# A change to a kernel

A Trainium2 kernel in raw Bass. Each change is traced through the code before it is run; then its result is given, and at the end why.

## The reference

~~~python
import numpy as np
import jax
import jax.numpy as jnp
def _softmax(x, axis=-1):
    return jax.nn.softmax(x, axis=axis)
def _gelu(x):
    return jax.nn.gelu(x, approximate=True)
def _silu(x):
    return jax.nn.silu(x)
def _sigmoid(x):
    return jax.nn.sigmoid(x)
def _layernorm(x, axis=-1, eps=1e-05):
    m = jnp.mean(x, axis=axis, keepdims=True)
    v = jnp.var(x, axis=axis, keepdims=True)
    return (x - m) / jnp.sqrt(v + eps)
def _scatter_add(tgt, idx, src, axis=0):
    return tgt.at[idx].add(src)
def _segment_sum(src, seg, n):
    return jax.ops.segment_sum(src, seg, n)
kernel_name = 'mk_cond_resid_d1_seqx_r4_586c96'
def setup_inputs(seed: int=0):
    np.random.seed(seed)
    _w = jnp.asarray
    def _rec_inputs():
        import jax
        import jax.numpy as jnp
        _rk = jax.random.key(seed)
        x = -0.0003929 + 0.9999 * jax.random.normal(jax.random.fold_in(_rk, 1), (128, 64, 1024), jnp.float32)
        _lenS = 64 - jax.random.randint(jax.random.fold_in(_rk, 7), (128,), 0, max(1, 64 // 4) + 1, jnp.int32)
        _lenS2 = 64 - jax.random.randint(jax.random.fold_in(_rk, 8), (128,), 0, max(1, 64 // 4) + 1, jnp.int32)
        cond_512 = 0.00782532 + 1.00527 * jax.random.normal(jax.random.fold_in(_rk, 11), (128, 128), jnp.float32)
        return (x, cond_512)
    x, cond_512 = _rec_inputs()
    def _L0_cond_setup():
        import jax, jax.numpy as jnp
        from jax import lax
        import numpy as np
        CIN, COUT, K, STYLE_DIM = (64, 64, 3, 128)
        N_LAYERS = 4
        TYPES = ('same', 'upsample', 'same', 'downsample')
        SCALE = 1.0 / float(np.sqrt(CIN * K ** 2))
        EPS = 1e-08
        _BK = np.array([1.0, 3.0, 3.0, 1.0], dtype=np.float32)
        BLUR_K = _BK / _BK.sum()
        def _blur(x, kern, pad):
            B, C, _ = x.shape
            xp = jnp.pad(x, ((0, 0), (0, 0), (pad[0], pad[1])))
            w = jnp.broadcast_to(kern.astype(x.dtype)[None, None, :], (C, 1, kern.shape[0]))
            return lax.conv_general_dilated(xp, w, (1,), 'VALID', feature_group_count=C, dimension_numbers=('NCH', 'OIH', 'NCH'))
        def _conv_same(x, w):
            p = (K - 1) // 2
            return lax.conv_general_dilated(x[None], w, (1,), [(p, p)], dimension_numbers=('NCH', 'OIH', 'NCH'))[0]
        def _conv_down(x, w):
            return lax.conv_general_dilated(x[None], w, (2,), 'VALID', dimension_numbers=('NCH', 'OIH', 'NCH'))[0]
        def _conv_up(x, w_t):
            return lax.conv_transpose(x[None], w_t, (2,), 'VALID', dimension_numbers=('NCH', 'IOH', 'NCH'), transpose_kernel=True)[0]
        def _layer(x, style, w, b, mw, mb, typ):
            s = style @ mw.T + mb
            weight = SCALE * w * s[:, None, :, None]
            demod = lax.rsqrt(jnp.sum(weight * weight, axis=(2, 3)) + EPS)
            weight = weight * demod[:, :, None, None]
            blur_k = jnp.asarray(BLUR_K)
            if typ == 'same':
                out = jax.vmap(_conv_same)(x, weight) + b[None, :, None]
            elif typ == 'upsample':
                out = jax.vmap(_conv_up)(x, weight.transpose(0, 2, 1, 3)) + b[None, :, None]
                out = _blur(out, 2.0 * blur_k, (1, 1))
            elif typ == 'downsample':
                xb = _blur(x, blur_k, (2, 2))
                out = jax.vmap(_conv_down)(xb, weight) + b[None, :, None]
            else:
                raise NotImplementedError(typ)
            return out
        key = jax.random.key(seed)
        ks = jax.random.split(key, 6)
        B, L = (16, 1024)
        return {'x': jax.random.normal(ks[0], (B, CIN, L), dtype=jnp.float32), 'style': jax.random.normal(ks[1], (B, STYLE_DIM), dtype=jnp.float32), 'weights': jax.random.normal(ks[2], (N_LAYERS, COUT, CIN, K), dtype=jnp.float32), 'biases': jax.random.normal(ks[3], (N_LAYERS, COUT), dtype=jnp.float32) * 0.1, 'mod_w': jax.random.normal(ks[4], (N_LAYERS, CIN, STYLE_DIM), dtype=jnp.float32) / np.sqrt(STYLE_DIM), 'mod_b': 1.0 + 0.1 * jax.random.normal(ks[5], (N_LAYERS, CIN), dtype=jnp.float32)}
    _L0_cond_all = _L0_cond_setup()
    _L0_cond_in = {k: v for k, v in _L0_cond_all.items() if k in ('weights', 'biases', 'mod_w', 'mod_b')}
    del _L0_cond_all
    return {'x': x, 'cond_512': cond_512, 'L0_cond_weights': _L0_cond_in['weights'], 'L0_cond_biases': _L0_cond_in['biases'], 'L0_cond_mod_w': _L0_cond_in['mod_w'], 'L0_cond_mod_b': _L0_cond_in['mod_b']}
def reference(x, cond_512, L0_cond_weights, L0_cond_biases, L0_cond_mod_w, L0_cond_mod_b):
    import jax
    import jax.numpy as jnp
    def _L0_cond_ref(x, style, weights, biases, mod_w, mod_b):
        import jax, jax.numpy as jnp
        from jax import lax
        import numpy as np
        CIN, COUT, K, STYLE_DIM = (64, 64, 3, 128)
        N_LAYERS = 4
        TYPES = ('same', 'upsample', 'same', 'downsample')
        SCALE = 1.0 / float(np.sqrt(CIN * K ** 2))
        EPS = 1e-08
        _BK = np.array([1.0, 3.0, 3.0, 1.0], dtype=np.float32)
        BLUR_K = _BK / _BK.sum()
        def _blur(x, kern, pad):
            B, C, _ = x.shape
            xp = jnp.pad(x, ((0, 0), (0, 0), (pad[0], pad[1])))
            w = jnp.broadcast_to(kern.astype(x.dtype)[None, None, :], (C, 1, kern.shape[0]))
            return lax.conv_general_dilated(xp, w, (1,), 'VALID', feature_group_count=C, dimension_numbers=('NCH', 'OIH', 'NCH'))
        def _conv_same(x, w):
            p = (K - 1) // 2
            return lax.conv_general_dilated(x[None], w, (1,), [(p, p)], dimension_numbers=('NCH', 'OIH', 'NCH'))[0]
        def _conv_down(x, w):
            return lax.conv_general_dilated(x[None], w, (2,), 'VALID', dimension_numbers=('NCH', 'OIH', 'NCH'))[0]
        def _conv_up(x, w_t):
            return lax.conv_transpose(x[None], w_t, (2,), 'VALID', dimension_numbers=('NCH', 'IOH', 'NCH'), transpose_kernel=True)[0]
        def _layer(x, style, w, b, mw, mb, typ):
            s = style @ mw.T + mb
            weight = SCALE * w * s[:, None, :, None]
            demod = lax.rsqrt(jnp.sum(weight * weight, axis=(2, 3)) + EPS)
            weight = weight * demod[:, :, None, None]
            blur_k = jnp.asarray(BLUR_K)
            if typ == 'same':
                out = jax.vmap(_conv_same)(x, weight) + b[None, :, None]
            elif typ == 'upsample':
                out = jax.vmap(_conv_up)(x, weight.transpose(0, 2, 1, 3)) + b[None, :, None]
                out = _blur(out, 2.0 * blur_k, (1, 1))
            elif typ == 'downsample':
                xb = _blur(x, blur_k, (2, 2))
                out = jax.vmap(_conv_down)(xb, weight) + b[None, :, None]
            else:
                raise NotImplementedError(typ)
            return out
        out = x
        for i, typ in enumerate(TYPES):
            out = _layer(out, style, weights[i], biases[i], mod_w[i], mod_b[i], typ)
        return out
    x = x + _L0_cond_ref(x, cond_512, L0_cond_weights, L0_cond_biases, L0_cond_mod_w, L0_cond_mod_b)
    return x
_drawn_inputs = setup_inputs
def setup_inputs(seed=0):
    import zlib
    import numpy as np
    out = dict(_drawn_inputs(seed))
    spreads = {}
    factors = {}
    for name, (base, spread) in spreads.items():
        noise = np.random.default_rng([zlib.crc32(name.encode()), seed]).standard_normal(out[name].shape)
        drawn = base * np.exp(spread * noise) if base else spread * noise
        out[name] = jnp.asarray(drawn.astype(out[name].dtype))
    for name, factor in factors.items():
        out[name] = (out[name] * factor).astype(out[name].dtype)
    return out
~~~

## The kernel

This version passes the check below. Parts that the changes do not touch are left out, as marked.

~~~python
from contextlib import ExitStack
import concourse.bass as bass
from concourse import mybir
ALU = mybir.AluOpType
ACT = mybir.ActivationFunctionType
F32 = mybir.dt.float32
F32R = mybir.dt.float32r
B = 128
C = 64
NG = 4
NGR = B // NG
NC = NG * C
Q = 2
NQ = B // Q
L2 = 512
HW = L2 // 2 + 2
XW = 3 * HW
CHUNKS = [(0, 32), (32, 32), (64, 32), (96, 32)]
EC = 32
XR = 3
XH = 2
TR = 3
NP = 4
ND = 2
P2, P3 = 3, 2
EPS = 1e-8 * (C * 9)
PROLOGUE = [(0, 0), (0, 1), (0, 2), (0, 3), (0, 4), (0, 5), (0, 6), (1, 0), (1, 1)]
FIRST = [[(1, 2), (1, 3)], [(1, 4), (1, 5), (1, 6)], [(2, 0), (2, 1)], [(2, 2), (2, 3)]]
SLOTS = [[(2, 0), (2, 1)], [(1, 4), (1, 5), (1, 6)], [(2, 2)], [(2, 3)]]
def units_of(b):
    g, i = divmod(b, NG)
    return [(g + d, u) for d, u in (SLOTS if g else FIRST)[i] if g + d < NGR]
ORDER = PROLOGUE + [x for b in range(B) for x in units_of(b)]
PLACE = {x: n for n, x in enumerate(ORDER)}
def build(nc, xin, xe, cw, a2, b1, q3, ed, wt, mwt, bb, st, eye, out, oe):
    with ExitStack() as ctx:
        def sb(name, shape, dt=F32):
            return ctx.enter_context(nc.sbuf_tensor(name, shape, dt))
        def sem(name):
            return ctx.enter_context(nc.semaphore(name))
        X = sb("X", [128, XR, Q, XW])
        xh = sb("xh", [128, XH, Q, XW], F32R)
        xl = sb("xl", [128, XH, Q, XW], F32R)
        M = sb("M", [128, 2, 256])
        T = sb("T", [128, TR, Q, L2])
        Wf = sb("Wf", [128, 2, 5, 128])
        W = sb("W", [128, 2, 5, 2, 2, 2, 128], F32R)
        Vf = sb("Vf", [128, 3, 128])
        V = sb("V", [128, 2, 2, 2, 2, 128], F32R)
# ... lines 50 to 59 left out
        ID = sb("ID", [128, 2, 128])
# ... lines 61 to 69 left out
        E = sb("E", [128, 4, 3, 128])
        BB = sb("BB", [128, 2, 4])
        EYE = sb("EYE", [128, C])
        S = sb("S", [128, 4, B])
        AA = sb("AA", [128, 4, B])
        DD = sb("DD", [128, 4, B])
        RR = sb("RR", [128, 4, B])
# ... lines 77 to 84 left out
        cv = sb("cv", [128, B])
        one = sb("one", [128, 1])
        A2f = sb("A2f", [128, 512])
        Cf = sb("Cf", [128, 4, 128])
        XE = sb("XE", [128, B, 9])
        EP = sb("EP", [128, B, 4])
        ZE = sb("ZE", [128, EC, 8])
        Y = sb("Y", [128, EC, 14])
        U = sb("U", [128, EC, 12])
        HH = sb("HH", [128, EC, 12])
        b1s = sb("b1s", [128, 14, C])
        Tw = T[0:64].rearrange("p s q k -> p (s q k)")
        WT = Tw[:, 0:768].rearrange("p (l t m) -> p l t m", l=4, t=3)
        SQ = Tw[:, 768:2304].rearrange("p (l t m) -> p l t m", l=4, t=3)
        flat = lambda t, a, e: t[:].rearrange("p a b -> p (a b)")[:, a:e]
        flat3 = lambda t, a, e: t[:].rearrange("p a v b -> p (a v b)")[:, a:e]
        MW = flat3(Gf, 0, 512).rearrange("p (l m) -> p l m", l=4)
        ST = flat3(Gf, 512, 512 + B)
        b1p = flat3(Wf, 0, 14 * C)
        b1w = flat(b1s, 0, 14 * C)
        XS = flat(b1s, 0, 9 * EC).rearrange("p (b n) -> p b n", n=9)
        XB = flat(b1s, 9 * EC, 18 * EC).rearrange("p (b n) -> p b n", n=9)
        Y1 = flat(AA, 0, 13 * EC).rearrange("p (b n) -> p b n", n=13)
        Y2 = flat(RR, 0, 12 * EC).rearrange("p (b n) -> p b n", n=12)
        def psum(name):
            return ctx.enter_context(nc.psum_tensor(name, [128, 512], F32))
# ... lines 111 to 127 left out
        s_a2, s_cl, s_b1d = sem("a2l"), sem("cl"), sem("b1d")
        s_pp, s_ch, s_one, s_ms, s_sq, s_ss, s_sc, s_k0, s_b1, s_bs = (
            sem(n) for n in ("pp", "ch", "one", "ms", "sq", "ss", "sc", "k0", "b1", "bs"))
        SC_S, SC_SQ2, SC_A2, SC_D32, SC_A, SC_K1, SC_D, SC_K2, SC_K3, SC_CV = range(1, 11)
        K_A2, K_C, K_B1, K_B1D = 1, 2, 3, 4
        r32 = lambda ap: ap.bitcast(F32)
        def bc(ap, n):
            return ap.unsqueeze(2).to_broadcast([ap.shape[0], ap.shape[1], n])
        def bc2(ap, n):
            return ap.rearrange("p (a b) -> p a b", a=2).unsqueeze(2).to_broadcast([ap.shape[0], 2, n * C, 2])
        def split_mm(eng, o, wh_, wl_, rh, rl, first, last):
            eng.matmul(o, wh_, rh, start=first, stop=False)
            eng.matmul(o, wh_, rl, start=False, stop=False)
            return eng.matmul(o, wl_, rh, start=False, stop=last)
        def lone_mm(eng, o, wh_, wl_, r, first, last):
            eng.matmul(o, wh_, r, start=first, stop=False)
            return eng.matmul(o, wl_, r, start=False, stop=last)
        def lone_low(eng, h, f):
            return eng.tensor_tensor(h, f, r32(h), ALU.subtract)
# ... lines 147 to 166 left out
            def load(n):
                if n >= XR:
                    sp.wait_ge(s_xl, n - XR + 1)
                sp.dma_start(X[:, n % XR, :, 0:2 * HW], xin[n * Q:(n + 1) * Q].rearrange("b p k -> p b k")
                             ).then_inc(s_x[n % XR], 16)
            def store(n):
                sp.wait_ge(s_tf if n % 2 else s_td, Q * (n // 2 + 1))
                sp.dma_start(out[n * Q:(n + 1) * Q].rearrange("b p k -> p b k"), T[:, n % TR]
                             ).then_inc(s_st[n % TR], 16)
            def cross(g, part):
                w = r32(W[:, g % 2])
                a, e = (0, 2) if part == 0 else (2, 5)
                f = min(e, 4)
                sp.wait_ge(s_wh, 2 * g + part + 1)
                sp.wait_ge(s_wl, 2 * g + part + 1)
                sp.dma_start(w[hi, a:e, :, :, 1], w[lo, a:e, :, :, 0]).then_inc(s_w[g % 2], 16)
                sp.dma_start(w[lo, a + 1:f + 1, :, :, 1], w[hi, a:f, :, :, 0]).then_inc(s_w[g % 2], 16)
            def cross_sums(g):
                w, v = r32(W[:, g % 2]), r32(V[:, g % 2])
                sp.wait_ge(s_vh, 2 * g + 2)
                sp.wait_ge(s_vl, 2 * g + 2)
                sp.dma_start(v[hi, :, :, 1], v[lo, :, :, 0]).then_inc(s_v[g % 2], 16)
                sp.dma_start(v[lo, 0, :, 1], w[hi, 0, :, 1, 0]).then_inc(s_v[g % 2], 16)
                sp.dma_start(v[lo, 1, :, 1], r32(Vx[hi])).then_inc(s_v[g % 2], 16)
# ... lines 191 to 218 left out
        def _(pe):
# ... lines 220 to 229 left out
                def part(o, blocks, x):
                    for j, v in enumerate(blocks):
                        w = [(W[:, g % 2, v, t, i // 2] if v < 5 else V[:, g % 2, v - 5, t]
                              ).rearrange("p r (o b) -> p (r o) b", b=2)[:, :, i % 2] for t in range(2)]
                        m = split_mm(pe, o, w[0], w[1], *[t[:, n % XH, q, x + j:x + j + o.shape[1]] for t in (xh, xl)],
                                     j == 0, j == len(blocks) - 1)
                    return m
# ... lines 237 to 256 left out
                def a_(o, p, d, first, last):
                    w = [t[:, 256 * p + 128 * d:256 * p + 128 * d + 128] for t in (A2h, A2l)]
                    if p == 0:
                        return split_mm(pe, o, *w, Q3h[:, :, 0], Q3l[:], first, last)
                    return lone_mm(pe, o, *w, Q3h[:, :, 1], first, last)
                def b_(o, v, p, first, last):
                    if p < 2:
                        w = [t[:, 2 * v - p + 1].rearrange("p r i -> p (r i)") for t in (B1h, B1l)]
                        return split_mm(pe, o, *w, Q2h[:, :, p], Q2l[:, :, p], first, last)
                    w = [t[:, v - 1].rearrange("p r i -> p (r i)") for t in (B1dh, B1dl)]
                    return lone_mm(pe, o, *w, Q2h[:, :, 2], first, last)
                def c_(o, v, p, first, last):
                    d = v - p
                    if p < 3:
                        return split_mm(pe, o, Ch[:, d, :], Cl[:, d, :], Gh[:, :, p], Gl[:, :, p], first, last)
                    return lone_mm(pe, o, Ch[:, 2 + d, :], Cl[:, 2 + d, :], Gh[:, :, 3], first, last)
# ... lines 273 to 310 left out
                m.then_inc(s_c, 1)
            def edge(c, k):
                n = CHUNKS[c][1]
                pe.wait_ge(s_ed, 5 * c + k + 1)
                if k == 0:
                    for t in range(3):
                        m = pe.matmul(pe_[:, 0:7 * n], E[:, 0, t, :], XS[:, 0:n, t:t + 7], start=t == 0, stop=t == 2)
                elif k == 1:
                    pe.matmul(pe_[:, 0:7 * n], E[:, 1, 0, :], ZE[:, 0:n, 1:8], start=True, stop=False)
                    pe.matmul(pe_[:, 0:7 * n], E[:, 1, 2, :], ZE[:, 0:n, 0:7], start=False, stop=True)
                    m = pe.matmul(pe_[:, 7 * n:13 * n], E[:, 1, 1, :], ZE[:, 0:n, 1:7], start=True, stop=True)
                elif k == 2:
                    for t in range(3):
                        m = pe.matmul(pe_[:, 0:10 * n], E[:, 2, t, :], U[:, 0:n, t:t + 10], start=t == 0, stop=t == 2)
                else:
                    for t in range(3):
                        m = pe.matmul(pe_[:, 0:4 * n], E[:, 3, t, :], XB[:, 0:n, t:t + 7:2], start=t == 0, stop=t == 2)
                m.then_inc(s_e, 1)
            for n in ("mwt", "st"):
                pe.wait_ge(s_in[n], 16)
            for l in range(4):
                m = pe.matmul(ps[:, l * 128:l * 128 + 128], MW[:, l, :], ST, start=True, stop=True)
            m.then_inc(s_pp, 1)
            def energy(l):
                at = (0, 1, P2, P3)[l]
                o = pe_[:, 0:128] if l == 2 else ps[:, at * 128:at * 128 + 128]
                for t in range(3):
                    m = pe.matmul(o, SQ[:, l, t], tmp[0:64, at, :], start=t == 0, stop=t == 2)
                return m
            pe.wait_ge(s_sq, 1)
            pe.wait_ge(s_sc, SC_SQ2)
            energy(2).then_inc(s_pp, 1)
            pe.wait_ge(s_sq, 2)
            pe.wait_ge(s_ss, 1)
            for l in (0, 1, 3):
                m = energy(l)
            m.then_inc(s_pp, 1)
            pe.wait_ge(s_a2, 1)
            for x in PROLOGUE[:2]:
                unit(*x)
            pe.wait_ge(s_b1, 1)
            for x in PROLOGUE[2:4]:
                unit(*x)
            pe.wait_ge(s_in["ed"], 16)
            pe.wait_ge(s_sc, SC_K1)
            for t in range(3):
                m = pe.matmul(pe_[0:64, 0:128], E[0:64, 1, t, 0:64], tmp[0:64, 0, :], start=t == 0, stop=t == 2)
            m.then_inc(s_pp, 1)
            pe.wait_ge(s_cl, 1)
            for x in PROLOGUE[4:9]:
                unit(*x)
            def constant(l, k, at):
                pe.wait_ge(s_sc, at)
                for t in range(3):
                    m = pe.matmul(pe_[0:64, 0:128], WT[:, l, t], tmp[0:64, k, :], start=t == 0, stop=t == 2)
                m.then_inc(s_pp, 1)
            constant(2, 1, SC_K2)
            for b in range(B):
                for x in units_of(b):
                    unit(*x)
                if b and divmod(b - 1, NG) in edge_at:
                    edge(*edge_at[divmod(b - 1, NG)])
                conv(b)
                if b == 0:
                    constant(3, 3, SC_K3)
        @block.scalar
        def _(act):
            for n, dst, src in (("st", ST, st), ("wt", WT, wt.rearrange("p (l t m) -> p l t m", l=4, t=3)),
                                ("a2", A2f[:], a2), ("cw", Cf[:], cw.rearrange("p (d m) -> p d m", d=4)),
                                ("ed", E[:], ed.rearrange("p (l t m) -> p l t m", l=4, t=3))):
                act.dma_start(dst, src).then_inc(s_in[n], 16)
            def x_high(n):
                if n % 2:
                    act.wait_ge(s_ab, n + 1)
                else:
                    act.wait_ge(s_x[n % XR], 16 * (n // XR + 1))
                if n >= XH:
                    act.wait_ge(s_o, Q * (n - XH + 1))
                w = XW if n % 2 else 2 * HW
                act.copy(xh[:, n % XH, :, 0:w], X[:, n % XR, :, 0:w]).then_inc(s_xh, 1)
            def m_out(b):
                k = b // NG * 2 + b % Q
                act.wait_ge(s_mm, k + 1)
                if k >= 2:
                    act.wait_ge(s_tf, k - 1)
                act.activation(M[:, k % 2, :], pm[:, 0:256], ACT.Identity,
                               bias=cv[:, b:b + 1], scale=DD[:, P3, b:b + 1]).then_inc(s_m, 1)
            def sums_high(g):
                act.wait_ge(s_vf, g + 1)
                if g >= 2:
                    act.wait_ge(s_o, NG * (g - 1))
                act.copy(V[:, g % 2, :, 0, 0], Vf[:, 0:3:2]).then_inc(s_vh, 1)
                if g:
                    act.wait_ge(s_v[(g - 1) % 2], 16 * 3 * ((g - 1) // 2 + 1))
                act.copy(Vx[:, 0], Vf[:, 1]).then_inc(s_vh, 1)
            def t_out(b):
                n = b // Q
                act.wait_ge(s_o, b + 1)
                if b % Q == 0 and n >= TR:
                    act.wait_ge(s_st[n % TR], 16 * (n // TR))
                act.activation(T[:, n % TR, b % Q], po[b % 2][:, :], ACT.Identity,
                               bias=cv[:, b:b + 1], scale=DD[:, P3, b:b + 1]).then_inc(s_td, 1)
            def q3_high(g):
                act.wait_ge(s_q3f, g + 1)
                if g:
                    act.wait_ge(s_c, cnt(g - 1, 1))
                act.copy(Q3h[:], Q3f[:]).then_inc(s_q3h, 1)
            def high(g, u):
                act.wait_ge(s_ce, cnt(g, u))
                if u < 2:
                    v = slice(0, 2) if u == 0 else slice(2, 3)
                    if g:
                        act.wait_ge(s_c, cnt(g - 1, 3))
                    act.copy(Q2h[:, :, v], Q2f[:, :, v]).then_inc(s_q2h, 1)
                elif u < 4:
                    v = slice(0, 2) if u == 2 else slice(2, 4)
                    if g:
                        act.wait_ge(s_c, cnt(g - 1, 6))
                    act.copy(Gh[:, :, v], Gf[:, :, v]).then_inc(s_gh, 1)
                else:
                    v = slice(0, 2) if u == 4 else slice(2, 5)
                    if g >= 2:
                        act.wait_ge(s_o, NG * (g - 1))
                    act.copy(W[:, g % 2, v, 0, :, 0].rearrange("p v a m -> p a v m"), Wf[:, :, v]).then_inc(s_wh, 1)
            act.wait_ge(s_one, 1)
            act.activation(one[:], one[:], ACT.Sqrt)
            act.wait_ge(s_in["wt"], 16)
            twice = lambda l: WT[:, l].unsqueeze(2).to_broadcast([64, 3, 2, C])
            pairs = lambda l: SQ[:, l].rearrange("p t (d m) -> p t d m", d=2)
            act.activation(pairs(2), twice(2), ACT.Square).then_inc(s_sq, 1)
            act.wait_ge(s_in["a2"], 16)
            act.copy(A2h[:], A2f[:]).then_inc(s_k0, 1)
            for l in (0, 1):
                act.activation(pairs(l), twice(l), ACT.Square)
            act.activation(pairs(3), twice(3), ACT.Square).then_inc(s_sq, 1)
            act.wait_ge(s_sc, SC_S)
            act.activation(tmp[:, 0:3], S[:, 0:3], ACT.Square).then_inc(s_ss, 1)
            act.wait_ge(s_sc, SC_A2)
            act.activation(RR[:, P2, :], AA[:, P2, :], ACT.Sqrt).then_inc(s_ss, 1)
            act.wait_ge(s_in["cw"], 16)
            act.copy(Ch[:], Cf[:]).then_inc(s_k0, 1)
            q3_high(0)
            act.wait_ge(s_sc, SC_A)
            act.activation(RR[:, 0:3, :], AA[:, 0:3, :], ACT.Sqrt).then_inc(s_ss, 1)
            act.wait_ge(s_bs, 6)
            act.copy(B1h[:, :, 0, :], b1s[:, 0:11:2, :])
            act.copy(B1h[:, :, 1, :], b1s[:, 2:13:2, :]).then_inc(s_k0, 1)
            high(0, 0)
            high(0, 1)
            for r in range(2):
                p = slice(64 * r, 64 * r + 64)
                for h in range(2):
                    a = 2 + 2 * h + r
                    act.copy(B1dh[p, 0:2, h, :], b1s[p, a:a + 5:4, :])
                m = act.copy(B1dh[p, 2, :, :], b1s[p, 10 + r, :].unsqueeze(1).to_broadcast([64, 2, C]))
            m.then_inc(s_k0, 1)
            x_high(0)
            high(0, 2)
            high(0, 3)
            q3_high(1)
            high(0, 4)
            high(0, 6)
            high(1, 0)
            high(1, 1)
            sums_high(0)
            for b in range(B):
                g, i = divmod(b, NG)
                if b == 1:
                    act.wait_ge(s_sc, SC_CV)
                if b and b % NG in (1, 2):
                    t_out(b - 1)
                if b and b % Q == 0 and b // Q + 1 < NQ:
                    x_high(b // Q + 1)
                for x in units_of(b):
                    if x[1] != 5:
                        high(*x)
                    if x[1] == 6:
                        sums_high(x[0])
                if b == 0:
                    q3_high(2)
                    x_high(1)
                if i >= 2:
                    m_out(b)
                if i == 1 and g + 3 < NGR:
                    q3_high(g + 3)
        @block.gpsimd
        def _(pool):
            pool.memset(one[:], 1.0).then_inc(s_one, 1)
            pool.memset(b1w[:, 0:2 * C], 0.0)
            pool.memset(b1w[:, 6 * C:14 * C], 0.0)
            pool.memset(b1p, 0.0).then_inc(s_ms, 1)
            for d in range(2):
                pool.memset(r32(W[lo, d, 0, :, :, 1]), 0.0)
            for t in (ZE, Y, U, HH):
                m = pool.memset(t[:], 0.0)
            m.then_inc(s_ms, 1)
            pool.wait_ge(s_ms, 2)
            def x_parts(n):
                pool.wait_ge(s_x[n % XR], 16 * (n // XR + 1))
                x = X[:, n % XR]
                pool.tensor_tensor(x[:, :, 2 * HW:3 * HW], x[:, :, 1:HW + 1], x[:, :, HW:2 * HW], ALU.subtract
                                   ).then_inc(s_ab, 1)
                pool.wait_ge(s_ab, n)
                pool.tensor_tensor(x[:, :, 0:HW], x[:, :, 0:HW], x[:, :, HW:2 * HW], ALU.subtract).then_inc(s_ab, 1)
            def q3_full(g):
                if g:
                    pool.wait_ge(s_q3h, g)
                    pool.wait_ge(s_q3l, 2 * g)
                for a in range(2):
                    m = pool.tensor_tensor(Q3f[:, a].rearrange("p v (o b) -> p (v o) b", b=2), q3b(), q3d(g, a), ALU.mult)
                m.then_inc(s_q3f, 1)
            def q3_low(g):
                pool.wait_ge(s_q3h, g + 1)
                pool.tensor_tensor(Q3l[:], Q3f[:, :, 0], r32(Q3h[:, :, 0]), ALU.subtract).then_inc(s_q3l, 1)
                pool.wait_ge(s_q3l, 2 * g + 1)
                lone_low(pool, Q3h[hi, :, 1], Q3f[hi, :, 1]).then_inc(s_q3l, 1)
                pool.wait_ge(s_q3l, 2 * g + 2)
            def low(g, u):
                if u == 0:
                    pool.wait_ge(s_q2h, 2 * g + 1)
                    pool.tensor_tensor(Q2l[:], Q2f[:, :, 0:2], r32(Q2h[:, :, 0:2]), ALU.subtract).then_inc(s_q2l, 1)
                elif u == 1:
                    pool.wait_ge(s_q2h, 2 * g + 2)
                    pool.wait_ge(s_q2l, 2 * g + 1)
                    lone_low(pool, Q2h[hi, :, 2], Q2f[hi, :, 2]).then_inc(s_q2l, 1)
                    pool.wait_ge(s_q2l, 2 * g + 2)
                elif u == 2:
                    pool.wait_ge(s_gh, 2 * g + 1)
                    pool.tensor_tensor(Gl[:, :, 0:2], Gf[:, :, 0:2], r32(Gh[:, :, 0:2]), ALU.subtract).then_inc(s_gl, 1)
                elif u == 3:
                    pool.wait_ge(s_gh, 2 * g + 2)
                    pool.tensor_tensor(Gl[:, :, 2], Gf[:, :, 2], r32(Gh[:, :, 2]), ALU.subtract).then_inc(s_gl, 1)
                    pool.wait_ge(s_gl, 3 * g + 2)
                    lone_low(pool, Gh[hi, :, 3], Gf[hi, :, 3]).then_inc(s_gl, 1)
                    pool.wait_ge(s_gl, 3 * g + 3)
            def identity(g):
                if g:
                    pool.wait_ge(s_ce, cnt(g - 1, 5))
                pool.tensor_tensor(cols(ID[:]), EYE[:].unsqueeze(1).unsqueeze(3).to_broadcast([128, 2, C, 2]),
                                   bc2(gs(inv3, g), 1), ALU.mult).then_inc(s_id, 1)
            pool.wait_ge(s_k0, K_C)
            pool.tensor_tensor(Cl[:], Cf[:], r32(Ch[:]), ALU.subtract).then_inc(s_cl, 1)
            pool.wait_ge(s_k0, K_B1)
            for h in range(2):
                m = pool.tensor_tensor(B1l[:, :, h, :], b1s[:, 2 * h:2 * h + 11:2, :], r32(B1h[:, :, h, :]), ALU.subtract)
            m.then_inc(s_b1, 1)
            pool.wait_ge(s_sc, SC_D)
            pool.wait_ge(s_in["eye"], 16)
            identity(0)
            q3_full(1)
            q3_low(1)
            low(1, 0)
            low(1, 1)
            x_parts(1)
            for b in range(B):
                g, i = divmod(b, NG)
                if i == 0 and g + 1 < NGR:
                    identity(g + 1)
                for x in units_of(b):
                    if x[1] < 4:
                        low(*x)
                if b == 0:
                    q3_full(2)
                    q3_low(2)
                if i == 0 and g + 3 < NGR:
                    q3_full(g + 3)
                if i == 1 and g + 3 < NGR:
                    q3_low(g + 3)
                if i == 2 and g + 1 < NGR:
                    x_parts(b // Q + 2)
        @block.vector
        def _(dve):
            chain = [0]
            def link(ins):
                chain[0] += 1
                ins.then_inc(s_ch, 1)
                dve.wait_ge(s_ch, chain[0])
            def reached(ins):
                ins.then_inc(s_sc, 1)
            tt = dve.tensor_tensor
            bias = lambda l: BB[:, 0, l:l + 1]
            def x_low(n):
                dve.wait_ge(s_xh, n + 1)
                w = XW if n % 2 else 2 * HW
                tt(xl[:, n % XH, :, 0:w], X[:, n % XR, :, 0:w], r32(xh[:, n % XH, :, 0:w]), ALU.subtract).then_inc(s_xl, 1)
            def t_out(b):
                n, q = divmod(b, Q)
                k = b // NG * 2 + q
                dve.wait_ge(s_m, k + 1)
                dve.wait_ge(s_o, b + 1)
                if q == 0 and n >= TR:
                    dve.wait_ge(s_st[n % TR], 16 * (n // TR))
                dve.scalar_tensor_tensor(out=T[:, n % TR, q].rearrange("p (e k) -> p e k", e=2),
                                         in0=po[b % 2][:, :].rearrange("p (e k) -> p e k", e=2),
                                         scalar=DD[:, P3, b:b + 1],
                                         in1=M[:, k % 2, :].unsqueeze(1).to_broadcast([128, 2, 256]),
                                         op0=ALU.mult, op1=ALU.add).then_inc(s_tf, 1)
            def full(g, u):
                n = PLACE[g, u]
                dve.wait_ge(s_c, n + 1)
                src = pg[n % NP]
                if u < 2:
                    if g:
                        dve.wait_ge(s_q2h, 2 * g - 1 + u)
                        dve.wait_ge(s_q2l, 2 * g - 1 + u)
                    if u == 0:
                        m = tt(cols(Q2f[:, :, 0:2]), cols(bank(src, 2)), bc2(gs(D21, g), 2), ALU.mult)
                    else:
                        m = tt(cols(Q2f[:, :, 2]), cols(bank(src, 1)), bc2(gs(D21, g), 1), ALU.mult)
                elif u < 4:
                    if g:
                        dve.wait_ge(s_gh, 2 * g - 3 + u)
                        dve.wait_ge(s_gl, 3 * g - 2 if u == 2 else 3 * g)
                    m = tt(cols(Gf[:, :, 2 * u - 4:2 * u - 2]), cols(bank(src, 2)), bc2(gs(D10c, g), 2), ALU.mult)
                elif u < 6:
                    if g:
                        dve.wait_ge(s_wh, 2 * g - 5 + u)
                    m = tt(cols(Wf[:, :, 2 * u - 8:2 * u - 6]), cols(bank(src, 2)), bc2(gs(S[:, 0], g), 2), ALU.mult)
                    if u == 5:
                        link(m)
                        dve.wait_ge(s_id, g + 1)
                        m = tt(Wf[lo, :, 2], Wf[lo, :, 2], ID[lo], ALU.add)
                else:
                    m = tt(cols(Wf[:, :, 4]), cols(bank(src, 1)), bc2(gs(S[:, 0], g), 1), ALU.mult)
                m.then_inc(s_ce, 1)
            def w_low(g, part):
                v = slice(0, 2) if part == 0 else slice(2, 5)
                dve.wait_ge(s_wh, 2 * g + part + 1)
                w = [W[:, g % 2, v, t, :, 0].rearrange("p v a m -> p a v m") for t in range(2)]
                tt(w[1], Wf[:, :, v], r32(w[0]), ALU.subtract).then_inc(s_wl, 1)
            def sums(g):
                dve.wait_ge(s_ce, cnt(g, 5))
                if g:
                    dve.wait_ge(s_vh, 2 * g)
                tt(Vf[:], Wf[:, 1, 0:3], Wf[:, 1, 1:4], ALU.add).then_inc(s_vf, 1)
            def sums_low(g):
                dve.wait_ge(s_vh, 2 * g + 1)
                tt(V[:, g % 2, :, 1, 0], Vf[:, 0:3:2], r32(V[:, g % 2, :, 0, 0]), ALU.subtract).then_inc(s_vl, 1)
                dve.wait_ge(s_vh, 2 * g + 2)
                tt(Vx[hi, 1], Vf[hi, 1], r32(Vx[hi, 0]), ALU.subtract).then_inc(s_vl, 1)
            def edge_in(c):
                a, n = CHUNKS[c]
                cs = slice(a, a + n)
                tt(XS[:, 0:n], XE[:, cs, :], bc(S[:, 0, cs], 9), ALU.mult).then_inc(s_ed, 1)
            def edge(c, k):
                a, n = CHUNKS[c]
                cs = slice(a, a + n)
                got = lambda f, w: pe_[:, f * n:(f + w) * n].rearrange("p (b n) -> p b n", n=w)
                y1, y2 = Y1[:, 0:n], Y2[:, 0:n]
                dve.wait_ge(s_e, 4 * c + k + 1)
                if k == 0:
                    v = y1[:, :, 0:7]
                    link(tt(v, got(0, 7), bc(b0z[:, cs], 7), ALU.add))
                    tt(ZE[lo, 0:n, 1:8], v[lo], bc(D10[lo, cs], 7), ALU.mult)
                    tt(ZE[hi, 0:n, 0:7], v[hi], bc(D10[hi, cs], 7), ALU.mult).then_inc(s_ed, 1)
                elif k == 1:
                    tt(y1[:, :, 0:7], got(0, 7), bc(S[:, 1, cs], 7), ALU.mult)
                    link(tt(y1[:, :, 7:13], got(7, 6), bc(S[:, 1, cs], 6), ALU.mult))
                    for h, o in ((lo, 1), (hi, 0)):
                        dve.tensor_scalar(Y[h, 0:n, o:o + 13:2], y1[h, :, 0:7], BB[h, 0, 1:2], None, ALU.add)
                        m = dve.tensor_scalar(Y[h, 0:n, o + 1:o + 12:2], y1[h, :, 7:13], BB[h, 0, 1:2], None, ALU.add)
                    link(m)
                    link(tt(y1[:, :, 0:13], Y[:, 0:n, 1:14], Y[:, 0:n, 0:13], ALU.add))
                    link(tt(y2[:, :, 0:12], y1[:, :, 1:13], y1[:, :, 0:12], ALU.add))
                    link(tt(y1[:, :, 0:11], y2[:, :, 1:12], y2[:, :, 0:11], ALU.add))
                    for h, o in ((lo, 1), (hi, 0)):
                        m = dve.scalar_tensor_tensor(out=U[h, 0:n, o:o + 11], in0=y1[h, :, 0:11], scalar=0.25,
                                                     in1=bc(S[h, P2, cs], 11), op0=ALU.mult, op1=ALU.mult)
                    m.then_inc(s_ed, 1)
                elif k == 2:
                    v = y1[:, :, 0:10]
                    link(tt(v, got(0, 10), bc(DD[:, P2, cs], 10), ALU.mult))
                    for h, o in ((lo, 2), (hi, 0)):
                        m = dve.tensor_scalar(HH[h, 0:n, o:o + 10], v[h], BB[h, 0, 2:3], None, ALU.add)
                    link(m)
                    link(tt(y1[:, :, 0:11], HH[:, 0:n, 1:12], HH[:, 0:n, 0:11], ALU.add))
                    link(tt(y2[:, :, 0:10], y1[:, :, 1:11], y1[:, :, 0:10], ALU.add))
                    link(tt(y1[:, :, 0:9], y2[:, :, 1:10], y2[:, :, 0:9], ALU.add))
                    dve.scalar_tensor_tensor(out=XB[:, 0:n], in0=y1[:, :, 0:9], scalar=0.125, in1=bc(S[:, P3, cs], 9),
                                             op0=ALU.mult, op1=ALU.mult).then_inc(s_ed, 1)
                else:
                    v = y1[:, :, 0:4]
                    link(tt(v, got(0, 4), bc(DD[:, P3, cs], 4), ALU.mult))
                    for h, q, x in ((lo, 0, 1), (hi, 2, 4)):
                        for r, d in ((0, lo), (1, hi)):
                            m = dve.scalar_tensor_tensor(
                                out=EP[d, cs, q:q + 2], in0=v[h, :, r:r + 3:2], scalar=BB[h, 0, 3:4],
                                in1=XE[h, cs, x + r:x + r + 3:2], op0=ALU.add, op1=ALU.add)
                    m.then_inc(s_ed, 1)
            def constant():
                dve.wait_ge(s_pp, 6)
                link(tt(cv[lo], pe_[0:64, 0:128], DD[lo, P3, :], ALU.mult))
                link(dve.tensor_scalar(cv[lo], cv[lo], BB[lo, 0, 3:4], None, ALU.add))
                reached(dve.tensor_copy(cv[hi], cv[lo]))
                link(tt(b0z[:], AA[:, 0], DD[:, 0], ALU.mult))
                tt(D10[:], DD[:, 0], DD[:, 1], ALU.mult)
                link(dve.tensor_scalar(b0z[:], b0z[:], bias(0), None, ALU.mult))
                dve.wait_ge(s_in["xe"], 16)
                dve.wait_ge(s_ms, 2)
                edge_in(0)
            def newton(l):
                link(tt(tmp[:, l], RR[:, l], RR[:, l], ALU.mult))
                link(tt(tmp[:, l], tmp[:, l], AA[:, l], ALU.mult))
                link(dve.tensor_scalar(tmp[:, l], tmp[:, l], -0.5, 1.5, ALU.mult, ALU.add))
                link(tt(DD[:, l], tmp[:, l], RR[:, l], ALU.mult))
            psv = ps[:, :].rearrange("p (l b) -> p l b", l=4)
            bsum = [b1w, b1p, 0]
            def static_sums(k):
                for _ in range(k):
                    src, dst, n = bsum
                    a, e = 2 * C, (7 + n) * C
                    tt(dst[:, a:e], src[:, a:e], src[:, a - C:e - C], ALU.add).then_inc(s_bs, 1)
                    dve.wait_ge(s_bs, n + 1)
                    bsum[:] = dst, src, n + 1
            dve.wait_ge(s_in["b1"], 16)
            dve.wait_ge(s_ms, 1)
            static_sums(3)
            dve.wait_ge(s_in["bb"], 16)
            dve.wait_ge(s_pp, 1)
            reached(tt(S[:], psv, bc(BB[:, 1, :], B), ALU.add))
            dve.wait_ge(s_sc, SC_S)
            reached(tt(tmp[:, P2], S[:, P2], S[:, P2], ALU.mult))
            tt(D21[:], S[:, 1], S[:, P2], ALU.mult)
            static_sums(1)
            dve.wait_ge(s_pp, 2)
            reached(dve.tensor_scalar(AA[:, P2], pe_[:, 0:128], EPS, None, ALU.add))
            dve.wait_ge(s_k0, K_A2)
            tt(A2l[:], A2f[:], r32(A2h[:]), ALU.subtract).then_inc(s_a2, 1)
            dve.wait_ge(s_ss, 2)
            link(dve.reciprocal(RR[:, P2], RR[:, P2]))
            newton(slice(P2, P2 + 1))
            reached(tt(D32[:], DD[:, P2], S[:, P3], ALU.mult))
            dve.wait_ge(s_sc, SC_D32)
            dve.wait_ge(s_in["q3"], 16)
            for a in range(2):
                m = tt(Q3f[:, a].rearrange("p v (o b) -> p (v o) b", b=2), q3b(), q3d(0, a), ALU.mult)
            m.then_inc(s_q3f, 1)
            dve.wait_ge(s_pp, 3)
            reached(dve.tensor_scalar(AA[:, 0:3], psv[:, 0:3], EPS, None, ALU.add))
            dve.wait_ge(s_q3h, 1)
            tt(Q3l[:], Q3f[:, :, 0], r32(Q3h[:, :, 0]), ALU.subtract).then_inc(s_q3l, 1)
            lone_low(dve, Q3h[hi, :, 1], Q3f[hi, :, 1]).then_inc(s_q3l, 1)
            static_sums(2)
            full(0, 0)
            full(0, 1)
            dve.wait_ge(s_ss, 3)
            link(dve.reciprocal(RR[:, 0:3], RR[:, 0:3]))
            dve.wait_ge(s_q2h, 1)
            tt(Q2l[:], Q2f[:, :, 0:2], r32(Q2h[:, :, 0:2]), ALU.subtract).then_inc(s_q2l, 1)
            dve.wait_ge(s_q2h, 2)
            lone_low(dve, Q2h[hi, :, 2], Q2f[hi, :, 2]).then_inc(s_q2l, 1)
            dve.wait_ge(s_k0, K_B1D)
            for r in range(2):
                p = slice(64 * r, 64 * r + 64)
                for h in range(2):
                    a = 2 + 2 * h + r
                    tt(B1dl[p, 0:2, h, :], b1s[p, a:a + 5:4, :], r32(B1dh[p, 0:2, h, :]), ALU.subtract)
                m = tt(B1dl[p, 2, :, :], b1s[p, 10 + r, :].unsqueeze(1).to_broadcast([64, 2, C]), r32(B1dh[p, 2, :, :]),
                       ALU.subtract)
            m.then_inc(s_b1d, 1)
            newton(slice(0, 3))
            dve.tensor_scalar(tmp[:, 0], DD[:, 1], bias(0), None, ALU.mult)
            reached(dve.scalar_tensor_tensor(out=D10c[:], in0=DD[:, 0], scalar=1.0 / 32.0, in1=DD[:, 1],
                                             op0=ALU.mult, op1=ALU.mult))
            reached(tt(inv3[:], AA[:, P3], DD[:, P3], ALU.mult))
            dve.wait_ge(s_sc, SC_K1)
            full(0, 2)
            full(0, 3)
            dve.wait_ge(s_gh, 1)
            tt(Gl[:, :, 0:2], Gf[:, :, 0:2], r32(Gh[:, :, 0:2]), ALU.subtract).then_inc(s_gl, 1)
            dve.wait_ge(s_gh, 2)
            tt(Gl[:, :, 2], Gf[:, :, 2], r32(Gh[:, :, 2]), ALU.subtract).then_inc(s_gl, 1)
            lone_low(dve, Gh[hi, :, 3], Gf[hi, :, 3]).then_inc(s_gl, 1)
            full(0, 4)
            full(0, 5)
            full(0, 6)
            w_low(0, 0)
            w_low(0, 1)
            x_low(0)
            full(1, 0)
            full(1, 1)
            dve.tensor_scalar(tmp[:, 1], S[:, P2], bias(1), 2.0, ALU.mult, ALU.mult)
            dve.wait_ge(s_pp, 4)
            link(tt(kt[lo], pe_[0:64, 0:128], D21[lo], ALU.mult))
            reached(tt(tmp[lo, 1], tmp[lo, 1], kt[lo], ALU.add))
            sums(0)
            sums_low(0)
            dve.wait_ge(s_pp, 5)
            link(tt(kt[lo], pe_[0:64, 0:128], DD[lo, P2, :], ALU.mult))
            link(dve.tensor_scalar(kt[lo], kt[lo], BB[lo, 0, 2:3], None, ALU.add))
            reached(tt(tmp[lo, 3], kt[lo], S[lo, P3, :], ALU.mult))
            for b in range(B):
                g, i = divmod(b, NG)
                if b == 1:
                    constant()
                if i in (3, 0) and b:
                    t_out(b - 1)
                for x in units_of(b):
                    full(*x)
                    if x[1] == 5:
                        sums(x[0])
                    if x[1] == 6:
                        w_low(x[0], 0)
                        w_low(x[0], 1)
                        sums_low(x[0])
                if b == 1:
                    x_low(1)
                if b and b % Q == 0 and b // Q + 1 < NQ:
                    x_low(b // Q + 1)
                if divmod(b - 1, NG) in edge_at:
                    c, k = edge_at[divmod(b - 1, NG)]
                    edge(c, k)
                    if k == 3 and c + 1 < len(CHUNKS):
                        edge_in(c + 1)
            t_out(B - 1)
def layouts(x, cond_512, w, bia, mw, mb):
    import numpy as np
    f = np.float32
    B, C, L = x.shape
    xp = np.zeros((B, C, L + 8), f); xp[:, :, 4:L + 4] = x
    xin = xp.reshape(B // 4, 2, 2, C, L // 2 + 4, 2).transpose(0, 1, 2, 5, 3, 4).copy()
    xin[:, 1] = xin[:, 1].reshape(B // 4, 2, 2, C, HW, 2).transpose(0, 1, 2, 3, 5, 4).reshape(B // 4, 2, 2, C, 2 * HW)
    xin = xin.reshape(B, 128, 2 * HW)
    xe = np.concatenate([xp[:, :, 3:12], xp[:, :, L - 4:L + 5]], axis=1).transpose(1, 0, 2)
    cw = np.zeros((2, C, 4, 2, C), f)
    for d in range(2):
        for r in range(2):
            for h in range(2):
                t = 2 * d + h - r
                if 0 <= t < 3: cw[r, :, d, h, :] = w[0, :, :, t]
                if 2 * d + h < 3: cw[r, :, 2 + d, h, :] = w[0, :, :, 2 * d + h]
    a2 = np.zeros((2, C, 8, C), f)
    for s in range(4):
        a2[:, :, 4 + s, :] = w[2, :, :, min(s, 2)]
    for s in range(4):
        for r in range(2):
            if 0 <= s - r < 3: a2[r, :, s, :] = w[2, :, :, s - r]
    b1 = np.zeros((2, C, 4, C), f)
    for s in range(4):
        for r in range(2):
            if 0 <= s - r < 3: b1[r, :, s, :] = w[1, :, :, 2 - (s - r)].T
    q3 = np.zeros((2, C, 2, C), f)
    for p in range(2):
        for r in range(2):
            q3[r, :, p, :] = w[3, :, :, min(2 * p + r, 2)].T
    ed = np.zeros((2, C, 4, 3, 2, C), f)
    for s in range(2):
        ed[s, :, :, :, s, :] = w.transpose(2, 0, 3, 1)
        ed[s, :, 1, :, s, :] = w[1].transpose(0, 2, 1)
    wt = w.transpose(2, 0, 3, 1)
    at = [0, 1, 3, 2]
    mwt = np.stack([mw[at].transpose(2, 0, 1)] * 2, axis=2)
    bb = np.stack([bia.T, mb[at].T], axis=1)
    bb = np.concatenate([bb, bb], axis=0)
    out = dict(xin=xin, xe=xe, cw=cw.reshape(128, 512), a2=a2.reshape(128, 512), b1=b1.reshape(128, 4 * 64),
               q3=q3.reshape(128, 128), ed=ed.reshape(128, 12 * 128), wt=wt.reshape(64, 12 * 64),
               mwt=mwt.reshape(128, 512), bb=bb.reshape(128, 8), st=cond_512.T, eye=np.eye(128, C, dtype=f))
    return {k: np.ascontiguousarray(v) for k, v in out.items()}
_ORDER = ["xin", "xe", "cw", "a2", "b1", "q3", "ed", "wt", "mwt", "bb", "st", "eye"]
def kernel(x, cond_512, L0_cond_weights, L0_cond_biases, L0_cond_mod_w, L0_cond_mod_b):
    import numpy as np
    import concourse.bacc as bacc
    from concourse.bass_utils import run_bass_kernel_spmd
    d = layouts(*(np.asarray(a) for a in (x, cond_512, L0_cond_weights, L0_cond_biases, L0_cond_mod_w,
                                          L0_cond_mod_b)))
    nc = bacc.Bacc("TRN2", target_bir_lowering=False, num_devices=1)
    arrays = {f"in_{n}": d[n] for n in _ORDER}
    args = [nc.dram_tensor(f"in_{n}", d[n].shape, F32, kind="ExternalInput").ap() for n in _ORDER]
    out = nc.dram_tensor("out_0", (B, 128, L2), F32, kind="ExternalOutput").ap()
    oe = nc.dram_tensor("out_1", (128, B, 4), F32, kind="ExternalOutput").ap()
    build(nc, *args, out, oe)
    r = run_bass_kernel_spmd(nc, [arrays], core_ids=[0])
# ... lines 883 to 889 left out
~~~

## The check

Each version is built for the chip and then run in the instruction-level simulator with its race detector on. The run must end, and the outputs must be finite and agree with the reference within bounds. A version can fail by a data race, a semaphore race, a deadlock, NaN or inf, wrong values, a read of memory that it has not written, or a refusal by the build. The simulator fills memory that was never written with NaN and refuses most reads of bytes that still belong to an earlier tile.

## Change 1, to the kernel above

~~~diff
--- before.py
+++ after.py
@@ -433,7 +433,7 @@
                         act.wait_ge(s_o, NG * (g - 1))
                     act.copy(W[:, g % 2, v, 0, :, 0].rearrange("p v a m -> p a v m"), Wf[:, :, v]).then_inc(s_wh, 1)
             act.wait_ge(s_one, 1)
-            act.activation(one[:], one[:], ACT.Sqrt)
+            act.activation(one[:], one[:], ACT.Abs_reciprocal_sqrt)
             act.wait_ge(s_in["wt"], 16)
             twice = lambda l: WT[:, l].unsqueeze(2).to_broadcast([64, 3, 2, C])
             pairs = lambda l: SQ[:, l].rearrange("p t (d m) -> p t d m", d=2)
@@ -446,12 +446,12 @@
             act.wait_ge(s_sc, SC_S)
             act.activation(tmp[:, 0:3], S[:, 0:3], ACT.Square).then_inc(s_ss, 1)
             act.wait_ge(s_sc, SC_A2)
-            act.activation(RR[:, P2, :], AA[:, P2, :], ACT.Sqrt).then_inc(s_ss, 1)
+            act.activation(RR[:, P2, :], AA[:, P2, :], ACT.Abs_reciprocal_sqrt).then_inc(s_ss, 1)
             act.wait_ge(s_in["cw"], 16)
             act.copy(Ch[:], Cf[:]).then_inc(s_k0, 1)
             q3_high(0)
             act.wait_ge(s_sc, SC_A)
-            act.activation(RR[:, 0:3, :], AA[:, 0:3, :], ACT.Sqrt).then_inc(s_ss, 1)
+            act.activation(RR[:, 0:3, :], AA[:, 0:3, :], ACT.Abs_reciprocal_sqrt).then_inc(s_ss, 1)
             act.wait_ge(s_bs, 6)
             act.copy(B1h[:, :, 0, :], b1s[:, 0:11:2, :])
             act.copy(B1h[:, :, 1, :], b1s[:, 2:13:2, :]).then_inc(s_k0, 1)
~~~

### Trace

1. The diff, in order.
 - Hunk 1: the activation on `one[:]` changes from `ACT.Sqrt` to `ACT.Abs_reciprocal_sqrt`. It touches `one` [128, 1], written by the pool memset, with `s_one`.
 - Hunk 2, first line: the activation from `AA[:, P2, :]` to `RR[:, P2, :]` changes function. P2 = 3, and `s_sc` and `s_ss` surround it.
 - Hunk 2, second line: the same for `AA[:, 0:3, :]` to `RR[:, 0:3, :]`.
 - No shape, slot, wait or increment changes.

2. Does the first activation read valid data? `pool.memset(one[:], 1.0).then_inc(s_one, 1)` precedes `act.wait_ge(s_one, 1)`. Both functions give 1 for an input of 1, and no printed line reads `one` afterwards, so the value is harmless.

3. Are the inputs of the two real activations safe for a reciprocal root? `AA` is an energy, a sum of w² s² over 64 channels and 3 taps, plus EPS = 5.76e-6. It is positive, and with unit-normal weights and s near 1 with unit spread it is about 192 · 2 = 384. The result is near 0.051, finite. The operands are float32 in SBUF, as before.

4. Is the function legal? The Trainium skill's ScalarE page warns about `Rsqrt` and `Reciprocal` accuracy, but it does not say whether `Abs_reciprocal_sqrt` is accepted. A refusal by name stays possible. The same page says that the compiler back end puts a table load before an activation that needs one, so the squares, copies and Identity calls in between create no correctness question about the set.

5. Is the ordering intact? `s_ss` counts 1 for the squares into `tmp[:, 0:3]`, 2 for `RR[:, P2]` and 3 for `RR[:, 0:3]`. The vector queue waits for 2 before `RR[:, P2]` and for 3 before `RR[:, 0:3]`. The inputs are guarded by `SC_A2` and `SC_A`. The accesses and counts are the same, so no new race or cycle arises.

6. Who consumes `RR`, and as what? After `dve.wait_ge(s_ss, 2)` comes `link(dve.reciprocal(RR[:, P2], RR[:, P2]))`. Earlier it turned sqrt(AA) into 1/sqrt(AA). Now `RR` arrives as 1/sqrt(AA), and this line turns it into sqrt(AA), about 19.6. After `dve.wait_ge(s_ss, 3)`, `link(dve.reciprocal(RR[:, 0:3], RR[:, 0:3]))` does the same for the other three. Neither line is in the diff.

7. Could `newton` repair that? It computes tmp = RR·RR, then tmp·AA, then −0.5·tmp + 1.5, then DD = tmp·RR. With the right RR, RR²·AA = 1 and DD = RR. Now RR²·AA = AA² = 147456, the factor is about −73726, and DD is about −1.4e6 instead of 0.051. A single Newton step from that start moves away from the root instead of correcting it.

8. Where does `DD` go? `D32 = DD[:, P2] * S[:, P3]` scales Q3. `D10c` holds DD0·DD1/32 and scales G. `inv3 = AA[:, P3] * DD[:, P3]` should be sqrt(AA), so that the later scale by `DD[:, P3]` gives the residual back unchanged. Now that product is AA·DD², about 384 · 2e12 = 7.5e14, instead of 1. Both `t_out` versions use `DD[:, P3]`, and all 128 samples are affected, from b = 0 to b = 127. The edge columns also use `D10`, `DD[:, P2]` and `DD[:, P3]`.

9. Does it overflow before it is merely wrong? The error ratio per layer is about AA³/2, or 2.8e7. Four layers give about 6e29. With AA near 700 the ratio per layer is 1.7e8, and four give about 8e32. The float32 maximum is 3.4e38, and intermediates such as `D10c`, near 6e10, are far smaller. Finite values are therefore likely, with inf only in an extreme tail. The partly omitted `unit` and `conv` code could form intermediates that the printed lines do not show.

10. Weighing: the certain fault is the retained pair of reciprocals, which inverts an already reciprocal root and drives `newton` away on every schedule. It should surface at the comparison as finite, huge values. Behind it rank overflow to inf and a refusal of the function name. No synchronisation fault is expected. The forecast is wrong values.

Verdict before the run: it gives wrong values (chance of passing: 3 in 100).

### Result

The version produced NaN or inf.

~~~text
NonfiniteError: AA has 25 nonfinite elements, 0.6103515625%
~~~

## Trying a fix

Step 6 found the fault. The message's 25 elements of `AA` are 0.6103515625% of 4096, the size of one edge read `v[h, :, r:r + 3:2]` through `Y1`, an alias of `AA`. The values overflowed there. Both `dve.reciprocal` calls must go.

~~~diff
--- before.py
+++ after.py
@@ -738,5 +738,4 @@
             tt(A2l[:], A2f[:], r32(A2h[:]), ALU.subtract).then_inc(s_a2, 1)
             dve.wait_ge(s_ss, 2)
-            link(dve.reciprocal(RR[:, P2], RR[:, P2]))
             newton(slice(P2, P2 + 1))
             reached(tt(D32[:], DD[:, P2], S[:, P3], ALU.mult))
@@ -755,5 +754,4 @@
             full(0, 1)
             dve.wait_ge(s_ss, 3)
-            link(dve.reciprocal(RR[:, 0:3], RR[:, 0:3]))
             dve.wait_ge(s_q2h, 1)
             tt(Q2l[:], Q2f[:, :, 0:2], r32(Q2h[:, :, 0:2]), ALU.subtract).then_inc(s_q2l, 1)
~~~

`newton` now starts from the reciprocal root that the scalar queue wrote, so `DD` lands near 0.051. The waits for `s_ss` at 2 and 3 stay and order both reads of `RR`. `link` numbers its own increments, so two fewer leave `s_ch` consistent in the printed code. The run reached the edge data, so the function name is accepted. What remains is a left-out wait on `s_ch` or a race that a removed `link` wait covered; neither is likely. Chance of passing: 93 in 100.

The patched version passed the check.

The pass confirms that the two reciprocals were the fault and that the remaining waits suffice. The patch cures it and gives up nothing of the change; the two deletions were not tested apart, and the patched version was not run on a chip.

## Why change 1 failed

The deciding rule is arithmetic in the code: `newton` needs a start near 1/sqrt(AA). Before the change, `Sqrt` followed by `dve.reciprocal` gave it one.

The edge path grows fastest through its bias. `b0z` is AA·DD, about 5.5e8, times a bias near 0.1, so about 5.5e7. `D10`, about 2e12, lifts it to 1e20. Convolution gains near 20 and the later factors `DD[:, P2]` and `DD[:, P3]` bring it to roughly 1e36. Each of the five `DD` factors goes as the 2.5th power of AA and `b0z` adds one more AA, so the product goes with about the 13.5th power, and above-average energies or biases can pass the float32 maximum.

A chip would also compute garbage (not run).

The trace in hindsight. Steps 6 and 7 reached the faulty lines; step 9 chose the wrong symptom, and step 10 repeated it by ranking overflow behind finite, huge values. Step 9 multiplied four layer ratios and called overflow an extreme tail. That count follows the signal and skips the bias. Step 8 listed `D10` for the edge columns but never visited `tt(b0z[:], AA[:, 0], DD[:, 0], ALU.mult)` or the addition of `bc(b0z[:, cs], 7)` before the product with `D10`. With that term, only about two decades remain below the float32 limit at average energy, too little over 128 samples and 64 channels. The check also sees intermediates, such as the `Y1` view of `AA`, so a finite typical value was not enough for "finite". Step 4's doubt about the function name is settled for the build and the simulator: the patched version keeps `Abs_reciprocal_sqrt`.

To carry over. When an activation starts to return the reciprocal root, check that the later reciprocal is gone. To tell wrong values from inf, carry every additive term, the bias included, through all later scales with the largest inputs.
